# A change to a kernel

A Trainium2 kernel in raw Bass. Each change is traced through the code before it is run; then its result is given, and at the end why.

## The inputs

From the reference program:

~~~python
kernel_name = 'mk_vit_tower_d1_tok_img1024_r4_d382f7'
~~~

The reference program's inputs, by name, type and shape:

~~~text
x: float32 [16, 3, 96, 96]
L0_tok_W: float32 [256, 768]
L0_tok_b: float32 [256]
L0_attn_ln1_w: float32 [256]
L0_attn_ln1_b: float32 [256]
L0_attn_ln2_w: float32 [256]
L0_attn_ln2_b: float32 [256]
L0_attn_att_tmk: float32 [1, 1, 256]
L0_attn_att_tmv: float32 [1, 1, 256]
L0_attn_att_tmr: float32 [1, 1, 256]
L0_attn_time_decay: float32 [256]
L0_attn_time_first: float32 [256]
L0_attn_Wk: float32 [256, 256]
L0_attn_Wv: float32 [256, 256]
L0_attn_Wr: float32 [256, 256]
L0_attn_Wo: float32 [256, 256]
L0_attn_ffn_tmk: float32 [1, 1, 256]
L0_attn_ffn_tmr: float32 [1, 1, 256]
L0_attn_Wkey: float32 [1024, 256]
L0_attn_Wrec: float32 [256, 256]
L0_attn_Wval: float32 [256, 1024]
L0_ffn_w_gate: float32 [768, 256]
L0_ffn_w_up: float32 [768, 256]
L0_ffn_w_down: float32 [256, 768]
~~~

## The kernel

This version passes the check below. Parts that the changes do not touch are left out, as marked.

~~~python
import concourse.bass as bass
from concourse import mybir
from contextlib import ExitStack
P = 128
D = 256
FB = D // P
IMGS, TOK = 16, 36
NT = IMGS * TOK
PATCH = 3 * 16 * 16
PK = PATCH // P
CH = 2
CI = IMGS // CH
CT = NT // CH
TP = TOK + 1
PW = CI * TP
HK = 1024 // P
FF = 768
FK = FF // P
QB = 32
NQB = FF * D // P // QB
LN_EPS = 1e-5
NEG = -1e38
RND = 1.5 * 2.0 ** 23
QMAX = 32767.0
TINY = 1e-12
VECS = ["L0_tok_b", "L0_attn_ln1_w", "L0_attn_ln1_b", "L0_attn_ln2_w", "L0_attn_ln2_b", "L0_attn_att_tmk",
        "L0_attn_att_tmv", "L0_attn_att_tmr", "L0_attn_time_decay", "L0_attn_time_first", "L0_attn_ffn_tmk",
        "L0_attn_ffn_tmr"]
def build(nc, patches_d, vecs_d, wtok_d, wk_d, wv_d, wr_d, wo_d, wrec_d, wkey_d, wval_d, wgate_d, wup_d,
          wdown_d, out_d):
    fp32 = mybir.dt.float32
    ALU = mybir.AluOpType
    ACT = mybir.ActivationFunctionType
    AX = mybir.AxisListType
    ctx = ExitStack()
    with ctx:
        def sb(name, *shape):
            return ctx.enter_context(nc.sbuf_tensor(name, list(shape), fp32))
        def sem(name):
            return ctx.enter_context(nc.semaphore(name))
        patches = sb("patches", P, CH, PK, CT)
        vecs = sb("vecs", P, len(VECS), FB)
        wtok = sb("wtok", P, PK, D)
        wk, wv, wr, wo, wrec = (sb(n, P, FB, D) for n in ("wk", "wv", "wr", "wo", "wrec"))
        wkey = sb("wkey", P, FB, HK * P)
        wval = sb("wval", P, HK, D)
        ffn_raw = sb("ffn_raw", P, 3, FF * D // P)
# ... lines 48 to 54 left out
        mean_w = sb("mean_w", P, P)
# ... lines 56 to 64 left out
        dev = sb("dev", P, FB, NT)
        sq = sb("sq", P, FB, NT)
        lnr = sb("lnr", P, CH, 2, CT)
        x0 = sb("x0", P, FB, NT)
        hn = sb("hn", P, FB, IMGS, TP)
        dm = sb("dm", P, FB, NT)
        xk, xv, xr = (sb(n, P, FB, NT) for n in ("xk", "xv", "xr"))
        hidden = ffn_raw[:, :, :].rearrange("p a b -> p (a b)").rearrange("p (k t) -> p k t", t=NT)
        PT = FB * IMGS * TP
        arena = sb("arena", P, 12 * PT)
        def padded(i, n=1):
            return arena[:, i * PT:(i + n) * PT].rearrange("p (b i t) -> p b i t", i=IMGS, t=TP)
        kp = padded(0)
        pp = padded(1)
        ex = [padded(2 + j) for j in range(4)]
        ex01, ex23 = padded(2, 2), padded(4, 2)
        ev = padded(6)
        aa, bb = padded(7), padded(8)
        def plain(i):
            return arena[:, i * PT:i * PT + FB * NT].rearrange("p (b t) -> p b t", t=NT)
# ... lines 85 to 87 left out
        num, den = sq, dm
        tmp = sb("tmp", P, FB, NT)
        def big(i):
            return arena[:, i * FK * NT:(i + 1) * FK * NT].rearrange("p (k t) -> p k t", t=NT)
# ... lines 92 to 97 left out
        fac = sb("fac", P, 5)
        raw = sb("raw", P, 5)
        ps = ctx.enter_context(nc.psum_tensor("ps", [P, 8, 512], fp32))
        names = (["in_patch%d" % c for c in range(CH)] + ["in_" + n for n in (
            "vecs", "wtok", "wk", "wv", "wr", "wo", "wrec", "wkey", "wval", "ffn0", "ffn1", "ffn2")] + ["stored"])
        dma = {n: sem(n) for n in names}
        zeroed, const_ready, ident_ready = sem("zeroed"), sem("const_ready"), sem("ident_ready")
        wneg_ready, wseg_ready = sem("wneg_ready"), sem("wseg_ready")
# ... lines 106 to 108 left out
        (tok_done, mean_done, var_done, k_done, v_done, r_done, o_done, rec_done, key_done, val_done) = (
            sem(n) for n in ("tok_done", "mean_done", "var_done", "k_done", "v_done", "r_done", "o_done",
                             "rec_done", "key_done", "val_done"))
        gate_done, up_done, down_done = sem("gate_done"), sem("up_done"), sem("down_done")
        h_ready, dev_ready, sq_ready, ln_ready, rstd_ready = (
            sem(n) for n in ("h_ready", "dev_ready", "sq_ready", "ln_ready", "rstd_ready"))
        norm_ready, x0_ready, hn_ready, dm_ready, mix_ready = (
            sem(n) for n in ("norm_ready", "x0_ready", "hn_ready", "dm_ready", "mix_ready"))
        kp_ready, v_ready, z_ready, abs_ready, ea_ready = (
            sem(n) for n in ("kp_ready", "v_ready", "z_ready", "abs_ready", "ea_ready"))
        pp_ready, arg01_ready, arg23_ready, diff_ready, exp01_ready, exp23_ready = (
            sem(n) for n in ("pp_ready", "arg01_ready", "arg23_ready", "diff_ready", "exp01_ready", "exp23_ready"))
        ev_ready, state_ready, n2_ready, part_ready, frac_ready = (
            sem(n) for n in ("ev_ready", "state_ready", "n2_ready", "part_ready", "frac_ready"))
        scaled_ready, lnden_ready, logq_ready, quot_ready, rw_ready = (
# ... lines 124 to 139 left out
        def cols(t, c):
            return t[:, :, c * CT:(c + 1) * CT]
        def imgs(t, c, b=None):
            t = cols(t, c) if b is None else t[:, b, c * CT:(c + 1) * CT]
            return t.rearrange("p b (i t) -> p b i t" if b is None else "p (i t) -> p i t", t=TOK)
        def now(t, c, b=None):
            s = slice(c * CI, (c + 1) * CI)
            return t[:, :, s, 1:TP] if b is None else t[:, b, s, 1:TP]
        def before(t, c, b=None):
            s = slice(c * CI, (c + 1) * CI)
            return t[:, :, s, 0:TOK] if b is None else t[:, b, s, 0:TOK]
        def run(t, c, b):
            return t[:, b, c * CI:(c + 1) * CI, :].rearrange("p i t -> p (i t)")
        def bank(n, count=1):
            return ps[:, n, 0:CT] if count == 1 else ps[:, n:n + count, 0:CT]
        def bank_imgs(n):
            return ps[:, n:n + 2, 0:CT].rearrange("p b (i t) -> p b i t", t=TOK)
        def twice(ap):
            return ap.unsqueeze(1).to_broadcast([P, FB, CT])
        TOKB, MEAN1, VAR1 = (0, 2), (4, 5), (6, 7)
        KB, VB, RB = (0, 6), (2, 0), (4, 2)
        WTB = (4, 5)
        OB, MEAN2, VAR2, RECB, KEYB, VALB = (6, 0), (2, 0), (3, 1), (4, 0), (2, 3), (6, 4)
        MEAN3, VAR3 = (6, 2), (7, 3)
        MEAN, VAR = (MEAN1, MEAN2, MEAN3), (VAR1, VAR2, VAR3)
        MXT, TOPB = 6, 7
        block = ctx.enter_context(nc.Block())
        @block.sync
        def _(sp):
            sp.dma_start(wtok[:, :, :], wtok_d).then_inc(dma["in_wtok"], 16)
            for c in range(CH):
                sp.dma_start(patches[:, c, :, :], patches_d[:, c, :, :]).then_inc(dma["in_patch%d" % c], 16)
            sp.dma_start(wk[:, :, :], wk_d).then_inc(dma["in_wk"], 16)
            sp.dma_start(wv[:, :, :], wv_d).then_inc(dma["in_wv"], 16)
            sp.dma_start(wr[:, :, :], wr_d).then_inc(dma["in_wr"], 16)
            for i, w in enumerate((wgate_d, wup_d, wdown_d)):
                sp.dma_start(ffn_raw[:, i, :], w).then_inc(dma["in_ffn%d" % i], 16)
            sp.dma_start(wo[:, :, :], wo_d).then_inc(dma["in_wo"], 16)
            sp.dma_start(wrec[:, :, :], wrec_d).then_inc(dma["in_wrec"], 16)
            sp.dma_start(wkey[:, :, :], wkey_d).then_inc(dma["in_wkey"], 16)
            sp.dma_start(wval[:, :, :], wval_d).then_inc(dma["in_wval"], 16)
            for c in range(CH):
                for m in range(FB):
                    sp.wait_ge(out_ready, FB * c + m + 1)
                    sp.dma_start(out_d[:, m, c * CT:(c + 1) * CT], x0[:, m, c * CT:(c + 1) * CT])\
                        .then_inc(dma["stored"], 16)
            sp.wait_ge(dma["stored"], 16 * CH * FB)
        @block.gpsimd
        def _(pool):
            pool.memset(ident[:, :], 0.0).then_inc(zeroed, 1)
            pool.memset(mean_w[:, :], 1.0 / D).then_inc(const_ready, 1)
            pool.memset(ones_row[:, :], 1.0).then_inc(const_ready, 1)
            pool.memset(eps1[:, :], LN_EPS).then_inc(const_ready, 1)
            pool.memset(eps2[:, :], LN_EPS * LN_EPS).then_inc(const_ready, 1)
            pool.memset(rnd[:, :], RND).then_inc(const_ready, 1)
            pool.wait_ge(zeroed, 1)
            pool.affine_select(out=ident[:, :], in_=ident[:, :], compare_op=ALU.not_equal, fill=1.0, base=0,
                               pattern=[[-1, P]], channel_multiplier=1).then_inc(ident_ready, 1)
            pool.memset(hn[:, :, :, 0:1], 0.0).then_inc(const_ready, 1)
            pool.memset(kp[:, :, :, 0:1], NEG).then_inc(const_ready, 1)
            for j in (0, 1):
                pool.memset(ex[j][:, :, :, 0:1], 0.0).then_inc(const_ready, 1)
            pool.memset(ev[:, :, :, 0:1], 0.0).then_inc(const_ready, 1)
            pool.memset(wseg[:, :, :, 0:1], NEG).then_inc(const_ready, 1)
            def weights(i):
                w3 = ffn_raw[:, i, :].rearrange("p (n q) -> p n q", q=QB)
                pool.wait_ge(binv_ready, i + 1)
                pool.tensor_tensor(w3, w3, binv[:, i, :].unsqueeze(2).to_broadcast([P, NQB, QB]),
                                   ALU.mult).then_inc(wdiv_ready, 1)
                pool.wait_ge(wround_ready, i + 1)
                pool.tensor_tensor(w3, w3, bmax[:, i, :].unsqueeze(2).to_broadcast([P, NQB, QB]),
                                   ALU.mult).then_inc(wq_ready, 1)
            def bonus(c):
                pool.wait_ge(exp23_ready, c + 1)
                pool.wait_ge(v_ready, c + 1)
                pool.tensor_tensor(imgs(tmp, c), now(ex[3], c), imgs(v, c), ALU.mult).then_inc(n2_ready, 1)
            weights(0)
            weights(1)
            bonus(0)
            weights(2)
            bonus(1)
            def hx(c):
                pool.wait_ge(x1_ready, c + 1)
                pool.tensor_tensor(cols(h, c), cols(h, c), cols(x0, c), ALU.add).then_inc(hx_ready, 1)
            def squares(c):
                for m in range(HK):
                    pool.wait_ge(relu_ready, HK * c + m + 1)
                    t = hidden[:, m, c * CT:(c + 1) * CT]
                    pool.tensor_tensor(t, t, t, ALU.mult).then_inc(hid_ready, 1)
            for c in range(CH):
                hx(c)
                squares(c)
        @block.scalar
        def _(act):
            act.dma_start(vecs[:, :, :], vecs_d).then_inc(dma["in_vecs"], 16)
            act.preload_act_table_set("natural_log_exp_and_others")
            act.wait_ge(dma["in_vecs"], 16)
            act.activation(wneg[:, :], decay, ACT.Exp).then_inc(wneg_ready, 1)
            act.wait_ge(const_ready, 5)
            def embed(c):
                act.wait_ge(tok_done, c + 1)
                for b in range(FB):
                    act.activation(h[:, b, c * CT:(c + 1) * CT], bank(TOKB[c] + b), ACT.Identity,
                                   bias=tok_b[:, b:b + 1]).then_inc(h_ready, 1)
            def square(n, c):
                act.wait_ge(dev_ready, CH * n + c + 1)
                act.activation(cols(sq, c), cols(dev, c), ACT.Square).then_inc(sq_ready, 1)
            def rstd(n, c):
                act.wait_ge(var_done, CH * n + c + 1)
                t = lnr[:, c, 0, :]
                act.activation(t, bank(VAR[n][c]), ACT.Ln, bias=eps1[:, :]).then_inc(ln_ready, 1)
                if n == 0:
                    act.activation(lnr[:, c, 1, :], bank(VAR[n][c]), ACT.Ln, bias=eps2[:, :],
                                   scale=1.0 + LN_EPS).then_inc(ln_ready, 1)
                    t = lnr[:, c, :, :]
                    act.wait_ge(ln_ready, 2 * (c + 1))
                else:
                    act.wait_ge(ln_ready, 2 * CH + CH * (n - 1) + c + 1)
                act.activation(t, t, ACT.Exp, scale=-0.5).then_inc(rstd_ready, 1)
            def affine(n, c):
                act.wait_ge(norm_ready, CH * n + c + 1)
                for b in range(FB):
                    w, o = ((ln1_w, ln1_b), (ln2_w, ln2_b))[n]
                    act.activation(now(hn, c, b), imgs(dev, c, b), ACT.Identity, bias=o[:, b:b + 1],
                                   scale=w[:, b:b + 1]).then_inc(hn_ready, 1)
            def heads(c):
                act.wait_ge(k_done, c + 1)
                act.activation(now(kp, c), bank_imgs(KB[c]), ACT.Copy).then_inc(kp_ready, 1)
                act.wait_ge(v_done, c + 1)
                act.activation(cols(v, c), bank(VB[c], 2), ACT.Copy).then_inc(v_ready, 1)
                act.wait_ge(r_done, c + 1)
                act.activation(cols(z, c), bank(RB[c], 2), ACT.Copy).then_inc(z_ready, 1)
                act.activation(cols(ea, c), bank(RB[c], 2), ACT.Abs).then_inc(abs_ready, 1)
                act.wait_ge(abs_ready, c + 1)
                act.activation(cols(ea, c), cols(ea, c), ACT.Exp, scale=-1.0).then_inc(ea_ready, 1)
            def exps(c):
                for t, asked, done in ((ex01, arg01_ready, exp01_ready), (ex23, arg23_ready, exp23_ready)):
                    act.wait_ge(asked, c + 1)
                    act.activation(now(t, c), now(t, c), ACT.Exp).then_inc(done, 1)
            def lnden(c):
                act.wait_ge(scaled_ready, c + 1)
                act.activation(cols(den, c), cols(den, c), ACT.Ln).then_inc(lnden_ready, 1)
            def quot(c):
                act.wait_ge(logq_ready, c + 1)
                act.activation(cols(den, c), cols(den, c), ACT.Exp).then_inc(quot_ready, 1)
            def weights_out(g0, g1):
                flat = ffn_w[:, :, :].rearrange("p a b -> p (a b)")
                for g in range(g0, g1):
                    act.wait_ge(wt_done, g + 1)
                    act.activation(flat[:, g * 512:(g + 1) * 512], ps[:, WTB[g % 2], :], ACT.Copy)\
                        .then_inc(wt_ready, 1)
            def soft(c):
                act.wait_ge(rec_done, c + 1)
                act.wait_ge(logq_ready, c + 1)
                act.wait_ge(scaled_ready, c + 1)
                act.activation(cols(z, c), bank(RECB[c], 2), ACT.Copy).then_inc(z_ready, 1)
                act.activation(cols(ea, c), bank(RECB[c], 2), ACT.Abs).then_inc(abs_ready, 1)
                act.wait_ge(abs_ready, CH + c + 1)
                act.activation(cols(ea, c), cols(ea, c), ACT.Exp, scale=-1.0).then_inc(ea_ready, 1)
                act.wait_ge(ea_ready, CH + c + 1)
                act.activation(cols(ea, c), cols(ea, c), ACT.Ln, bias=1.0).then_inc(soft_ready, 1)
            def recsig(c):
                act.wait_ge(logsig_ready, c + 1)
                act.activation(cols(ea, c), cols(ea, c), ACT.Exp).then_inc(recsig_ready, 1)
            def relu(c, m):
                act.wait_ge(key_done, HK * c + m + 1)
                if c == 0 and m == 0:
                    act.wait_ge(wt_done, 9)
                act.activation(hidden[:, m, c * CT:(c + 1) * CT], bank(KEYB[m % 2]), ACT.Relu)\
                    .then_inc(relu_ready, 1)
            embed(0)
            embed(1)
            square(0, 0)
            square(0, 1)
            rstd(0, 0)
            rstd(0, 1)
            affine(0, 0)
            affine(0, 1)
            heads(0)
            exps(0)
            heads(1)
            exps(1)
            weights_out(0, 3)
            lnden(0)
            quot(0)
            weights_out(3, 9)
            square(1, 0)
            rstd(1, 0)
            lnden(1)
            quot(1)
            affine(1, 0)
            soft(0)
            recsig(0)
            for m in range(HK):
                relu(0, m)
            square(1, 1)
            rstd(1, 1)
            affine(1, 1)
            soft(1)
            recsig(1)
            for m in range(4):
# ... lines 341 to 352 left out
            def evacuate(dst, done, ready, m):
                for c in range(CH):
                    act.wait_ge(done, CH * m + c + 1)
                    act.activation(dst[:, m, c * CT:(c + 1) * CT], bank((CH * m + c) % 6), ACT.Copy)\
                        .then_inc(ready, 1)
# ... lines 358 to 384 left out
        def _(dve):
            def round_weights(i):
                dve.wait_ge(dma["in_ffn%d" % i], 16)
                w3 = ffn_raw[:, i, :].rearrange("p (n q) -> p n q", q=QB)
                dve.tensor_reduce(bmax[:, i, :], w3, AX.X, ALU.max, apply_absolute_value=True)\
                    .then_inc(bmax_ready, 1)
                dve.wait_ge(bmax_ready, i + 1)
                dve.tensor_scalar(bmax[:, i, :], bmax[:, i, :], 1.0 / 7.0, TINY, ALU.mult, ALU.max)\
                    .then_inc(bscale_ready, 1)
                dve.wait_ge(bscale_ready, i + 1)
                dve.reciprocal(binv[:, i, :], bmax[:, i, :]).then_inc(binv_ready, 1)
            def round_weights2(i):
                dve.wait_ge(wdiv_ready, i + 1)
                dve.tensor_scalar(ffn_raw[:, i, :], ffn_raw[:, i, :], RND, RND, ALU.add, ALU.subtract)\
                    .then_inc(wround_ready, 1)
            def deviation(n, c):
                src = x0 if n == 1 else h
                dve.wait_ge(mean_done, CH * n + c + 1)
                dve.tensor_tensor(cols(dev, c), cols(src, c), twice(bank(MEAN[n][c])), ALU.subtract)\
                    .then_inc(dev_ready, 1)
            def normalise(n, c):
                dve.wait_ge(rstd_ready, CH * n + c + 1)
                if n == 0:
                    dve.tensor_tensor(cols(x0, c), cols(dev, c), twice(lnr[:, c, 0, :]), ALU.mult)\
                        .then_inc(x0_ready, 1)
                    dve.wait_ge(x0_ready, c + 1)
                dve.tensor_tensor(cols(dev, c), cols(dev, c), twice(lnr[:, c, 1 if n == 0 else 0, :]), ALU.mult)\
                    .then_inc(norm_ready, 1)
            def mix(n, c):
                dve.wait_ge(hn_ready, FB * (CH * n + c + 1))
                if n == 1:
                    dve.wait_ge(rw_ready, c + 1)
                dve.tensor_tensor(imgs(dm, c), now(hn, c), before(hn, c), ALU.subtract).then_inc(dm_ready, 1)
                dve.wait_ge(dm_ready, CH * n + c + 1)
                pairs = ((xk, tmk), (xv, tmv), (xr, tmr)) if n == 0 else ((xk, ftmk), (xr, ftmr))
                for dst, m in pairs:
                    for b in range(FB):
                        dve.scalar_tensor_tensor(imgs(dst, c, b), imgs(dm, c, b), m[:, b:b + 1],
                                                 before(hn, c, b), ALU.mult, ALU.add).then_inc(mix_ready, 1)
            def maxima(c):
                dve.wait_ge(kp_ready, c + 1)
                for b in range(FB):
                    dve.tensor_tensor_scan(run(pp, c, b), wseg[:, b, :, :].rearrange("p i t -> p (i t)"),
                                           run(kp, c, b), NEG, ALU.add, ALU.max).then_inc(pp_ready, 1)
                dve.wait_ge(pp_ready, FB * (c + 1))
                for b in range(FB):
                    dve.scalar_tensor_tensor(now(ex[0], c, b), before(pp, c, b), wneg[:, b:b + 1],
                                             now(pp, c, b), ALU.add, ALU.subtract)
                dve.tensor_tensor(now(ex[1], c), now(kp, c), now(pp, c), ALU.subtract).then_inc(arg01_ready, 1)
                for b in range(FB):
                    dve.scalar_tensor_tensor(now(ex[3], c, b), now(kp, c, b), first[:, b:b + 1],
                                             before(pp, c, b), ALU.add, ALU.subtract).then_inc(diff_ready, 1)
                dve.wait_ge(diff_ready, FB * (c + 1) + c)
                dve.tensor_scalar(now(ex[2], c), now(ex[3], c), 0.0, -1.0, ALU.max, ALU.mult)\
                    .then_inc(diff_ready, 1)
                dve.wait_ge(diff_ready, (FB + 1) * (c + 1))
                dve.tensor_scalar(now(ex[3], c), now(ex[3], c), 0.0, None, ALU.min).then_inc(arg23_ready, 1)
            def states(c):
                dve.wait_ge(exp01_ready, c + 1)
                dve.wait_ge(v_ready, c + 1)
                dve.tensor_tensor(now(ev, c), now(ex[1], c), imgs(v, c), ALU.mult).then_inc(ev_ready, 1)
                for b in range(FB):
                    dve.tensor_tensor_scan(run(bb, c, b), run(ex[0], c, b), run(ex[1], c, b), 0.0,
                                           ALU.mult, ALU.add).then_inc(state_ready, 1)
                dve.wait_ge(ev_ready, c + 1)
                for b in range(FB):
                    dve.tensor_tensor_scan(run(aa, c, b), run(ex[0], c, b), run(ev, c, b), 0.0,
                                           ALU.mult, ALU.add).then_inc(state_ready, 1)
            def fraction(c):
                dve.wait_ge(exp23_ready, c + 1)
                dve.wait_ge(state_ready, 2 * FB * (c + 1))
                dve.tensor_tensor(imgs(den, c), now(ex[2], c), before(bb, c), ALU.mult).then_inc(part_ready, 1)
                dve.tensor_tensor(imgs(num, c), now(ex[2], c), before(aa, c), ALU.mult).then_inc(part_ready, 1)
                dve.wait_ge(part_ready, 2 * c + 1)
                dve.tensor_tensor(imgs(den, c), imgs(den, c), now(ex[3], c), ALU.add).then_inc(frac_ready, 1)
                dve.wait_ge(n2_ready, c + 1)
                dve.wait_ge(part_ready, 2 * c + 2)
                dve.tensor_tensor(cols(num, c), cols(num, c), cols(tmp, c), ALU.add).then_inc(frac_ready, 1)
                dve.wait_ge(frac_ready, 2 * c + 1)
                dve.wait_ge(ea_ready, c + 1)
                dve.scalar_tensor_tensor(cols(den, c), cols(ea, c), 1.0, cols(den, c), ALU.add, ALU.mult)\
                    .then_inc(scaled_ready, 1)
            def logq(c):
                dve.wait_ge(lnden_ready, c + 1)
                dve.scalar_tensor_tensor(cols(den, c), cols(z, c), 0.0, cols(den, c), ALU.min, ALU.subtract)\
                    .then_inc(logq_ready, 1)
            def rwkv(c):
                dve.wait_ge(quot_ready, c + 1)
                dve.wait_ge(frac_ready, 2 * c + 2)
                dve.tensor_tensor(cols(xk, c), cols(num, c), cols(den, c), ALU.mult).then_inc(rw_ready, 1)
            def residual(c):
                dve.wait_ge(o_done, c + 1)
                dve.tensor_tensor(cols(x0, c), cols(x0, c), bank(OB[c], 2), ALU.add).then_inc(x1_ready, 1)
            def logsig(c):
                dve.wait_ge(soft_ready, c + 1)
                dve.scalar_tensor_tensor(cols(ea, c), cols(z, c), 0.0, cols(ea, c), ALU.min, ALU.subtract)\
                    .then_inc(logsig_ready, 1)
            def channel_out(c):
                dve.wait_ge(val_done, c + 1)
                dve.wait_ge(recsig_ready, c + 1)
                dve.tensor_tensor(cols(xv, c), cols(ea, c), bank(VALB[c], 2), ALU.mult).then_inc(gated_ready, 1)
                dve.wait_ge(gated_ready, c + 1)
                dve.wait_ge(hx_ready, c + 1)
                dve.tensor_tensor(cols(h, c), cols(h, c), cols(xv, c), ALU.add).then_inc(h2_ready, 1)
            dve.wait_ge(wneg_ready, 1)
            dve.tensor_scalar(wneg[:, :], wneg[:, :], -1.0, None, ALU.mult).then_inc(wneg_ready, 1)
            dve.wait_ge(wneg_ready, 2)
            dve.memset(wseg[:, :, :, 1:TP], 0.0).then_inc(wseg_ready, 1)
            dve.wait_ge(wseg_ready, 1)
            for b in range(FB):
                dve.tensor_scalar(wseg[:, b, :, 1:TP], wseg[:, b, :, 1:TP], wneg[:, b:b + 1], None, ALU.add)\
                    .then_inc(wseg_ready, 1)
            dve.wait_ge(wseg_ready, 1 + FB)
            deviation(0, 0)
            deviation(0, 1)
            round_weights(0)
            normalise(0, 0)
            normalise(0, 1)
            dve.wait_ge(const_ready, 11)
            mix(0, 0)
            mix(0, 1)
            round_weights2(0)
            round_weights(1)
            maxima(0)
            round_weights2(1)
            round_weights(2)
            states(0)
            maxima(1)
            fraction(0)
            round_weights2(2)
            logq(0)
            rwkv(0)
            states(1)
            residual(0)
            deviation(1, 0)
            fraction(1)
            logq(1)
            normalise(1, 0)
            rwkv(1)
            mix(1, 0)
            logsig(0)
            residual(1)
            deviation(1, 1)
            normalise(1, 1)
            mix(1, 1)
            logsig(1)
# ... lines 531 to 542 left out
            def reduce_max(i, count, ready, seen):
                dve.wait_ge(ready, seen)
                dve.tensor_reduce(mx1[:, i:i + 1], mx[:, i, 0:count], AX.X, ALU.max).then_inc(mx1_ready, 1)
            def core_max(i):
                dve.wait_ge(mxt_done, i + 1)
                dve.tensor_reduce(top[0:1, i:i + 1], ps[0:1, MXT, 0:P], AX.X, ALU.max).then_inc(top_ready, 1)
            steps = [0]
            def small(ins):
                steps[0] += 1
                ins.then_inc(scale_step, 1)
                dve.wait_ge(scale_step, steps[0])
            def scale(i, one):
                dve.wait_ge(topb_done, i + 1)
                if one is None:
                    small(dve.tensor_scalar(sc[:, i:i + 1], ps[:, TOPB, 0:1], 1.0 / QMAX, TINY, ALU.mult, ALU.max))
                    dve.reciprocal(fac[:, i:i + 1], sc[:, i:i + 1]).then_inc(scale_ready, 1)
                    return
                small(dve.tensor_scalar(raw[:, i:i + 1], ps[:, TOPB, 0:1], one, 1.0 / QMAX, ALU.mult, ALU.mult))
                small(dve.tensor_scalar(sc[:, i:i + 1], raw[:, i:i + 1], TINY, None, ALU.max))
                small(dve.reciprocal(isc[:, i:i + 1], sc[:, i:i + 1]))
                dve.tensor_scalar(fac[:, i:i + 1], isc[:, i:i + 1], one, None, ALU.mult).then_inc(scale_ready, 1)
# ... lines 564 to 623 left out
            for c in range(CH):
                for m in range(FB):
                    dve.wait_ge(down_done, FB * c + m + 1)
                    s = slice(c * CT, (c + 1) * CT)
                    dve.scalar_tensor_tensor(x0[:, m, s], bank(FB * c + m), sc[:, 4:5], h[:, m, s], ALU.mult,
                                             ALU.add).then_inc(out_ready, 1)
        @block.tensor
        def _(pe):
            def product(dst, w, src, m, c, blocks, rhs=None):
                for k in range(blocks):
                    r = src[:, k, c * CT:(c + 1) * CT] if rhs is None else rhs(k)
                    last = pe.matmul(dst, w[:, k, m * P:(m + 1) * P], r, start=(k == 0), stop=(k == blocks - 1))
                return last
            def embed(c):
                pe.wait_ge(dma["in_patch%d" % c], 16)
                for m in range(FB):
                    last = product(bank(TOKB[c] + m), wtok, None, m, c, PK, lambda k: patches[:, c, k, :])
                last.then_inc(tok_done, 1)
            def spread(dst, src, c):
                for k in range(FB):
                    last = pe.matmul(dst, mean_w[:, :], src[:, k, c * CT:(c + 1) * CT], start=(k == 0),
                                     stop=(k == FB - 1))
                return last
            def project(w, src, banks, done, c):
                for m in range(FB):
                    last = product(bank(banks[c] + m), w, src, m, c, FB)
                last.then_inc(done, 1)
            def heads(c):
                pe.wait_ge(mix_ready, 3 * FB * (c + 1))
                if c == 0:
                    pe.wait_ge(dma["in_wk"], 16)
                    pe.wait_ge(dma["in_wv"], 16)
                    pe.wait_ge(dma["in_wr"], 16)
                    pe.wait_ge(h_ready, FB * CH)
                    pe.wait_ge(dev_ready, CH)
                else:
                    pe.wait_ge(ln_ready, 2 * CH)
                    pe.wait_ge(kp_ready, 1)
                project(wk, xk, KB, k_done, c)
                project(wv, xv, VB, v_done, c)
                if c == 1:
                    pe.wait_ge(v_ready, 1)
                project(wr, xr, RB, r_done, c)
            def weights(i):
                pe.wait_ge(wq_ready, i + 1)
                if i == 0:
                    pe.wait_ge(ident_ready, 1)
                    pe.wait_ge(z_ready, 1)
                    pe.wait_ge(abs_ready, 1)
                kb, mb = (FB, FK) if i < 2 else (FK, FB)
                for g in range(3):
                    n = 3 * i + g
                    if n >= 2:
                        pe.wait_ge(wt_ready, n - 1)
                    for j in range(4):
                        k, m = divmod(4 * g + j, mb)
                        last = pe.transpose(ps[:, WTB[n % 2], j * P:(j + 1) * P],
                                            ffn_raw[:, i, (m * kb + k) * P:(m * kb + k + 1) * P], ident[:, :])
                    last.then_inc(wt_done, 1)
            def wkv_out(c):
                if c == 0:
                    pe.wait_ge(dma["in_wo"], 16)
                pe.wait_ge(kp_ready, CH)
                pe.wait_ge(v_ready, CH)
                pe.wait_ge(rw_ready, c + 1)
                project(wo, xk, OB, o_done, c)
            pe.wait_ge(dma["in_wtok"], 16)
            for c in range(CH):
                embed(c)
            pe.wait_ge(const_ready, 1)
            for c in range(CH):
                pe.wait_ge(h_ready, FB * (c + 1))
                spread(bank(MEAN1[c]), h, c).then_inc(mean_done, 1)
            for c in range(CH):
                pe.wait_ge(sq_ready, c + 1)
                spread(bank(VAR1[c]), sq, c).then_inc(var_done, 1)
            heads(0)
            heads(1)
            weights(0)
            weights(1)
            def norm2(c):
                pe.wait_ge(x1_ready, c + 1)
                if c == 0:
                    pe.wait_ge(z_ready, CH)
                    pe.wait_ge(abs_ready, CH)
                spread(bank(MEAN2[c]), x0, c).then_inc(mean_done, 1)
                pe.wait_ge(sq_ready, CH + c + 1)
                spread(bank(VAR2[c]), sq, c).then_inc(var_done, 1)
            def receptance(c):
                if c == 0:
                    pe.wait_ge(dma["in_wrec"], 16)
                    pe.wait_ge(wt_ready, 9)
                else:
                    pe.wait_ge(dev_ready, CH + 2)
                    pe.wait_ge(ln_ready, 3 * CH)
                pe.wait_ge(mix_ready, 3 * FB * CH + 2 * FB * (c + 1))
                project(wrec, xr, RECB, rec_done, c)
            def keys(c, m0, m1):
                if (c, m0) == (0, 0):
                    pe.wait_ge(dma["in_wkey"], 16)
                    pe.wait_ge(dev_ready, CH + 1)
                    pe.wait_ge(ln_ready, 2 * CH + 1)
                for m in range(m0, m1):
                    n = HK * c + m
                    if n >= 2:
                        pe.wait_ge(relu_ready, n - 1)
                    product(bank(KEYB[m % 2]), wkey, xk, m, c, FB).then_inc(key_done, 1)
            def values(c):
                if c == 0:
                    pe.wait_ge(dma["in_wval"], 16)
                else:
                    pe.wait_ge(z_ready, CH + 1)
                    pe.wait_ge(abs_ready, CH + 1)
                for k in range(HK):
                    pe.wait_ge(hid_ready, HK * c + k + 1)
                    for m in range(FB):
                        last = pe.matmul(bank(VALB[c] + m), wval[:, k, m * P:(m + 1) * P],
                                         hidden[:, k, c * CT:(c + 1) * CT], start=(k == 0), stop=(k == HK - 1))
                last.then_inc(val_done, 1)
            def norm3(c):
                pe.wait_ge(h2_ready, c + 1)
                if c == 1:
                    pe.wait_ge(relu_ready, HK * CH)
                spread(bank(MEAN3[c]), h, c).then_inc(mean_done, 1)
                pe.wait_ge(sq_ready, 2 * CH + c + 1)
                spread(bank(VAR3[c]), sq, c).then_inc(var_done, 1)
            wkv_out(0)
            weights(2)
            norm2(0)
            receptance(0)
            keys(0, 0, HK)
            wkv_out(1)
            norm2(1)
            values(0)
            receptance(1)
            keys(1, 0, 4)
# ... lines 760 to 763 left out
            def spread_max(i):
                pe.wait_ge(mx1_ready, i + 1)
                if i == 0:
                    pe.wait_ge(dev_ready, 3 * CH)
                    pe.wait_ge(ln_ready, 4 * CH)
                    pe.wait_ge(const_ready, 2)
                else:
                    pe.wait_ge(scale_ready, i)
                pe.transpose(ps[0:1, MXT, 0:P], mx1[:, i:i + 1], ident[:, :]).then_inc(mxt_done, 1)
                pe.wait_ge(top_ready, i + 1)
                pe.matmul(ps[:, TOPB, 0:1], ones_row[0:1, :], top[0:1, i:i + 1], start=True, stop=True)\
                    .then_inc(topb_done, 1)
            def expand(w, done, ready, before_ready):
                for m in range(FK):
                    for c in range(CH):
                        n = CH * m + c
                        if n < 6 and before_ready is not None:
                            pe.wait_ge(before_ready, CH * FK - 6 + n + 1)
                        if n >= 6:
                            pe.wait_ge(ready, n - 5)
                        if m == 0 and w is wgate:
                            pe.wait_ge(xq_ready, c + 1)
                        product(bank(n % 6), w, xk, m, c, FB).then_inc(done, 1)
# ... lines 787 to 802 left out
def kernel(**inputs):
# ... lines 804 to 806 left out
    def inner(w):
        return w.reshape(-1, P, w.shape[1]).transpose(1, 0, 2)
    def outer(w):
        return w.reshape(-1, P, w.shape[1]).transpose(1, 0, 2).reshape(P, -1)
# ... lines 811 to 824 left out
    for name, a in arrays.items():
        feeds[name + "_dram"] = np.ascontiguousarray(a)
        args.append(nc.dram_tensor(name + "_dram", a.shape, mybir.dt.float32, kind="ExternalInput").ap())
    out = nc.dram_tensor("out_dram", (P, FB, NT), mybir.dt.float32, kind="ExternalOutput").ap()
# ... lines 829 to 833 left out
~~~

## The check

Each version is built for the chip and then run in the instruction-level simulator with its race detector on. The run must end, and the outputs must be finite and agree with the reference within bounds. A version can fail by a data race, a semaphore race, a deadlock, NaN or inf, wrong values, a read of memory that it has not written, or a refusal by the build. The simulator fills memory that was never written with NaN and refuses most reads of bytes that still belong to an earlier tile. The race detector takes semaphore waits and drains, with what follows from them, as order. Queue order serves between TensorE's matmuls and transposes, except in the row-tile case below; on another engine it does not order a compute instruction's write after an earlier compute instruction's read, whatever the distance. It also counts as data races, when nothing orders them, two engines on one PSUM bank and 32-partition quadrant, reads included; two matmuls from different row tiles of one tiling mode into one bank and quadrant; and two Pool instructions in which different Q7 cores both read or both write the same 16 partitions, the cores being counted from each operand's start partition. A wait on an engine's compute instruction covers its earlier compute instructions. Most reads of SBUF or PSUM bytes last written under another tensor's name are refused, padding included.

## Change 1, to the kernel above

~~~diff
--- before.py
+++ after.py
@@ -8,6 +8,8 @@
 NT = IMGS * TOK
 PATCH = 3 * 16 * 16
 PK = PATCH // P
+WARM = 12
+PIECES = 3
 CH = 2
 CI = IMGS // CH
 CT = NT // CH
@@ -98,8 +100,9 @@
         fac = sb("fac", P, 5)
         raw = sb("raw", P, 5)
         ps = ctx.enter_context(nc.psum_tensor("ps", [P, 8, 512], fp32))
-        names = (["in_patch%d" % c for c in range(CH)] + ["in_" + n for n in (
-            "vecs", "wtok", "wk", "wv", "wr", "wo", "wrec", "wkey", "wval", "ffn0", "ffn1", "ffn2")] + ["stored"])
+        names = (["in_patch0_%d" % j for j in range(PIECES)] + ["in_wtok%d" % j for j in range(PIECES)]
+                 + ["in_patch1"] + ["in_" + n for n in (
+            "vecs", "wk", "wv", "wr", "wo", "wrec", "wkey", "wval", "ffn0", "ffn1", "ffn2")] + ["stored"])
         dma = {n: sem(n) for n in names}
         zeroed, const_ready, ident_ready = sem("zeroed"), sem("const_ready"), sem("ident_ready")
         wneg_ready, wseg_ready = sem("wneg_ready"), sem("wseg_ready")
@@ -116,8 +119,9 @@
             sem(n) for n in ("norm_ready", "x0_ready", "hn_ready", "dm_ready", "mix_ready"))
         kp_ready, v_ready, z_ready, abs_ready, ea_ready = (
             sem(n) for n in ("kp_ready", "v_ready", "z_ready", "abs_ready", "ea_ready"))
-        pp_ready, arg01_ready, arg23_ready, diff_ready, exp01_ready, exp23_ready = (
-            sem(n) for n in ("pp_ready", "arg01_ready", "arg23_ready", "diff_ready", "exp01_ready", "exp23_ready"))
+        pp_ready, arg01_ready, arg2_ready, arg3_ready, diff_ready, exp01_ready, exp23_ready = (
+            sem(n) for n in ("pp_ready", "arg01_ready", "arg2_ready", "arg3_ready", "diff_ready", "exp01_ready", "exp23_ready"))
+        num_ready = sem("num_ready")
         ev_ready, state_ready, n2_ready, part_ready, frac_ready = (
             sem(n) for n in ("ev_ready", "state_ready", "n2_ready", "part_ready", "frac_ready"))
         scaled_ready, lnden_ready, logq_ready, quot_ready, rw_ready = (
@@ -166,14 +170,17 @@
         block = ctx.enter_context(nc.Block())
         @block.sync
         def _(sp):
-            sp.dma_start(wtok[:, :, :], wtok_d).then_inc(dma["in_wtok"], 16)
-            for c in range(CH):
-                sp.dma_start(patches[:, c, :, :], patches_d[:, c, :, :]).then_inc(dma["in_patch%d" % c], 16)
+            for j in range(PIECES):
+                s = slice(j * PK // PIECES, (j + 1) * PK // PIECES)
+                sp.dma_start(wtok[:, s, :], wtok_d[:, s, :]).then_inc(dma["in_wtok%d" % j], 16)
+                sp.dma_start(patches[:, 0, s, :], patches_d[:, 0, s, :]).then_inc(dma["in_patch0_%d" % j], 16)
+            sp.dma_start(ffn_raw[:, 0, :], wgate_d).then_inc(dma["in_ffn0"], 16)
+            sp.dma_start(patches[:, 1, :, :], patches_d[:, 1, :, :]).then_inc(dma["in_patch1"], 16)
+            sp.dma_start(ffn_raw[:, 1, :], wup_d).then_inc(dma["in_ffn1"], 16)
             sp.dma_start(wk[:, :, :], wk_d).then_inc(dma["in_wk"], 16)
             sp.dma_start(wv[:, :, :], wv_d).then_inc(dma["in_wv"], 16)
             sp.dma_start(wr[:, :, :], wr_d).then_inc(dma["in_wr"], 16)
-            for i, w in enumerate((wgate_d, wup_d, wdown_d)):
-                sp.dma_start(ffn_raw[:, i, :], w).then_inc(dma["in_ffn%d" % i], 16)
+            sp.dma_start(ffn_raw[:, 2, :], wdown_d).then_inc(dma["in_ffn2"], 16)
             sp.dma_start(wo[:, :, :], wo_d).then_inc(dma["in_wo"], 16)
             sp.dma_start(wrec[:, :, :], wrec_d).then_inc(dma["in_wrec"], 16)
             sp.dma_start(wkey[:, :, :], wkey_d).then_inc(dma["in_wkey"], 16)
@@ -213,10 +220,19 @@
                 pool.wait_ge(exp23_ready, c + 1)
                 pool.wait_ge(v_ready, c + 1)
                 pool.tensor_tensor(imgs(tmp, c), now(ex[3], c), imgs(v, c), ALU.mult).then_inc(n2_ready, 1)
+                pool.wait_ge(n2_ready, c + 1)
+                pool.wait_ge(part_ready, 2 * c + 2)
+                pool.tensor_tensor(cols(num, c), cols(num, c), cols(tmp, c), ALU.add).then_inc(num_ready, 1)
+            def outer_norm(c):
+                pool.wait_ge(rstd_ready, c + 1)
+                pool.tensor_tensor(cols(x0, c), cols(dev, c), twice(lnr[:, c, 0, :]), ALU.mult)\
+                    .then_inc(x0_ready, 1)
             weights(0)
             weights(1)
+            outer_norm(0)
+            outer_norm(1)
+            weights(2)
             bonus(0)
-            weights(2)
             bonus(1)
             def hx(c):
                 pool.wait_ge(x1_ready, c + 1)
@@ -237,8 +253,8 @@
             act.activation(wneg[:, :], decay, ACT.Exp).then_inc(wneg_ready, 1)
             act.wait_ge(const_ready, 5)
             def embed(c):
-                act.wait_ge(tok_done, c + 1)
                 for b in range(FB):
+                    act.wait_ge(tok_done, FB * c + b + 1)
                     act.activation(h[:, b, c * CT:(c + 1) * CT], bank(TOKB[c] + b), ACT.Identity,
                                    bias=tok_b[:, b:b + 1]).then_inc(h_ready, 1)
             def square(n, c):
@@ -260,7 +276,7 @@
                 act.wait_ge(norm_ready, CH * n + c + 1)
                 for b in range(FB):
                     w, o = ((ln1_w, ln1_b), (ln2_w, ln2_b))[n]
-                    act.activation(now(hn, c, b), imgs(dev, c, b), ACT.Identity, bias=o[:, b:b + 1],
+                    act.activation(now(hn, c, b), imgs(tmp if n == 0 else dev, c, b), ACT.Identity, bias=o[:, b:b + 1],
                                    scale=w[:, b:b + 1]).then_inc(hn_ready, 1)
             def heads(c):
                 act.wait_ge(k_done, c + 1)
@@ -272,10 +288,16 @@
                 act.activation(cols(ea, c), bank(RB[c], 2), ACT.Abs).then_inc(abs_ready, 1)
                 act.wait_ge(abs_ready, c + 1)
                 act.activation(cols(ea, c), cols(ea, c), ACT.Exp, scale=-1.0).then_inc(ea_ready, 1)
-            def exps(c):
-                for t, asked, done in ((ex01, arg01_ready, exp01_ready), (ex23, arg23_ready, exp23_ready)):
-                    act.wait_ge(asked, c + 1)
-                    act.activation(now(t, c), now(t, c), ACT.Exp).then_inc(done, 1)
+            def exps01(c):
+                act.wait_ge(arg01_ready, c + 1)
+                act.activation(now(ex01, c), now(ex01, c), ACT.Exp).then_inc(exp01_ready, 1)
+            def exps23(c):
+                act.wait_ge(diff_ready, FB * (c + 1))
+                act.activation(now(ex[2], c), now(ex[3], c), ACT.Relu).then_inc(arg2_ready, 1)
+                act.wait_ge(arg2_ready, c + 1)
+                act.activation(now(ex[3], c), now(ex[3], c), ACT.Relu, scale=-1.0).then_inc(arg3_ready, 1)
+                act.wait_ge(arg3_ready, c + 1)
+                act.activation(now(ex23, c), now(ex23, c), ACT.Exp, scale=-1.0).then_inc(exp23_ready, 1)
             def lnden(c):
                 act.wait_ge(scaled_ready, c + 1)
                 act.activation(cols(den, c), cols(den, c), ACT.Ln).then_inc(lnden_ready, 1)
@@ -308,33 +330,36 @@
                 act.activation(hidden[:, m, c * CT:(c + 1) * CT], bank(KEYB[m % 2]), ACT.Relu)\
                     .then_inc(relu_ready, 1)
             embed(0)
+            square(0, 0)
+            rstd(0, 0)
             embed(1)
-            square(0, 0)
+            affine(0, 0)
             square(0, 1)
-            rstd(0, 0)
             rstd(0, 1)
-            affine(0, 0)
             affine(0, 1)
             heads(0)
-            exps(0)
+            exps01(0)
+            exps23(0)
             heads(1)
-            exps(1)
+            exps01(1)
+            exps23(1)
             weights_out(0, 3)
             lnden(0)
             quot(0)
-            weights_out(3, 9)
+            weights_out(3, 6)
+            lnden(1)
             square(1, 0)
+            quot(1)
             rstd(1, 0)
-            lnden(1)
-            quot(1)
+            weights_out(6, 9)
             affine(1, 0)
+            square(1, 1)
+            rstd(1, 1)
             soft(0)
             recsig(0)
+            affine(1, 1)
             for m in range(HK):
                 relu(0, m)
-            square(1, 1)
-            rstd(1, 1)
-            affine(1, 1)
             soft(1)
             recsig(1)
             for m in range(4):
@@ -404,11 +429,8 @@
                     .then_inc(dev_ready, 1)
             def normalise(n, c):
                 dve.wait_ge(rstd_ready, CH * n + c + 1)
-                if n == 0:
-                    dve.tensor_tensor(cols(x0, c), cols(dev, c), twice(lnr[:, c, 0, :]), ALU.mult)\
-                        .then_inc(x0_ready, 1)
-                    dve.wait_ge(x0_ready, c + 1)
-                dve.tensor_tensor(cols(dev, c), cols(dev, c), twice(lnr[:, c, 1 if n == 0 else 0, :]), ALU.mult)\
+                dst = tmp if n == 0 else dev
+                dve.tensor_tensor(cols(dst, c), cols(dev, c), twice(lnr[:, c, 1 if n == 0 else 0, :]), ALU.mult)\
                     .then_inc(norm_ready, 1)
             def mix(n, c):
                 dve.wait_ge(hn_ready, FB * (CH * n + c + 1))
@@ -434,11 +456,6 @@
                 for b in range(FB):
                     dve.scalar_tensor_tensor(now(ex[3], c, b), now(kp, c, b), first[:, b:b + 1],
                                              before(pp, c, b), ALU.add, ALU.subtract).then_inc(diff_ready, 1)
-                dve.wait_ge(diff_ready, FB * (c + 1) + c)
-                dve.tensor_scalar(now(ex[2], c), now(ex[3], c), 0.0, -1.0, ALU.max, ALU.mult)\
-                    .then_inc(diff_ready, 1)
-                dve.wait_ge(diff_ready, (FB + 1) * (c + 1))
-                dve.tensor_scalar(now(ex[3], c), now(ex[3], c), 0.0, None, ALU.min).then_inc(arg23_ready, 1)
             def states(c):
                 dve.wait_ge(exp01_ready, c + 1)
                 dve.wait_ge(v_ready, c + 1)
@@ -457,10 +474,7 @@
                 dve.tensor_tensor(imgs(num, c), now(ex[2], c), before(aa, c), ALU.mult).then_inc(part_ready, 1)
                 dve.wait_ge(part_ready, 2 * c + 1)
                 dve.tensor_tensor(imgs(den, c), imgs(den, c), now(ex[3], c), ALU.add).then_inc(frac_ready, 1)
-                dve.wait_ge(n2_ready, c + 1)
-                dve.wait_ge(part_ready, 2 * c + 2)
-                dve.tensor_tensor(cols(num, c), cols(num, c), cols(tmp, c), ALU.add).then_inc(frac_ready, 1)
-                dve.wait_ge(frac_ready, 2 * c + 1)
+                dve.wait_ge(frac_ready, c + 1)
                 dve.wait_ge(ea_ready, c + 1)
                 dve.scalar_tensor_tensor(cols(den, c), cols(ea, c), 1.0, cols(den, c), ALU.add, ALU.mult)\
                     .then_inc(scaled_ready, 1)
@@ -470,7 +484,7 @@
                     .then_inc(logq_ready, 1)
             def rwkv(c):
                 dve.wait_ge(quot_ready, c + 1)
-                dve.wait_ge(frac_ready, 2 * c + 2)
+                dve.wait_ge(num_ready, c + 1)
                 dve.tensor_tensor(cols(xk, c), cols(num, c), cols(den, c), ALU.mult).then_inc(rw_ready, 1)
             def residual(c):
                 dve.wait_ge(o_done, c + 1)
@@ -495,36 +509,36 @@
                 dve.tensor_scalar(wseg[:, b, :, 1:TP], wseg[:, b, :, 1:TP], wneg[:, b:b + 1], None, ALU.add)\
                     .then_inc(wseg_ready, 1)
             dve.wait_ge(wseg_ready, 1 + FB)
+            round_weights(0)
+            round_weights(1)
+            round_weights2(0)
             deviation(0, 0)
+            normalise(0, 0)
+            dve.wait_ge(const_ready, 11)
+            round_weights2(1)
+            mix(0, 0)
             deviation(0, 1)
-            round_weights(0)
-            normalise(0, 0)
+            round_weights(2)
             normalise(0, 1)
-            dve.wait_ge(const_ready, 11)
-            mix(0, 0)
             mix(0, 1)
-            round_weights2(0)
-            round_weights(1)
             maxima(0)
-            round_weights2(1)
-            round_weights(2)
             states(0)
             maxima(1)
             fraction(0)
-            round_weights2(2)
+            states(1)
             logq(0)
             rwkv(0)
-            states(1)
+            fraction(1)
             residual(0)
+            logq(1)
             deviation(1, 0)
-            fraction(1)
-            logq(1)
+            rwkv(1)
+            round_weights2(2)
             normalise(1, 0)
-            rwkv(1)
+            residual(1)
             mix(1, 0)
+            deviation(1, 1)
             logsig(0)
-            residual(1)
-            deviation(1, 1)
             normalise(1, 1)
             mix(1, 1)
             logsig(1)
@@ -634,10 +648,15 @@
                     r = src[:, k, c * CT:(c + 1) * CT] if rhs is None else rhs(k)
                     last = pe.matmul(dst, w[:, k, m * P:(m + 1) * P], r, start=(k == 0), stop=(k == blocks - 1))
                 return last
-            def embed(c):
-                pe.wait_ge(dma["in_patch%d" % c], 16)
-                for m in range(FB):
-                    last = product(bank(TOKB[c] + m), wtok, None, m, c, PK, lambda k: patches[:, c, k, :])
+            def embed(c, m):
+                for k in range(PK):
+                    if c == 0 and m == 0 and k * PIECES % PK == 0:
+                        pe.wait_ge(dma["in_wtok%d" % (k * PIECES // PK)], 16)
+                        pe.wait_ge(dma["in_patch0_%d" % (k * PIECES // PK)], 16)
+                    if c == 1 and m == 0 and k == 0:
+                        pe.wait_ge(dma["in_patch1"], 16)
+                    last = pe.matmul(bank(TOKB[c] + m), wtok[:, k, m * P:(m + 1) * P], patches[:, c, k, :],
+                                     start=(k == 0), stop=(k == PK - 1))
                 last.then_inc(tok_done, 1)
             def spread(dst, src, c):
                 for k in range(FB):
@@ -649,20 +668,25 @@
                     last = product(bank(banks[c] + m), w, src, m, c, FB)
                 last.then_inc(done, 1)
             def heads(c):
-                pe.wait_ge(mix_ready, 3 * FB * (c + 1))
                 if c == 0:
                     pe.wait_ge(dma["in_wk"], 16)
+                    pe.wait_ge(h_ready, FB * CH)
+                else:
+                    pe.wait_ge(ln_ready, 2 * CH)
+                pe.wait_ge(mix_ready, 3 * FB * c + FB)
+                project(wk, xk, KB, k_done, c)
+                if c == 0:
                     pe.wait_ge(dma["in_wv"], 16)
+                else:
+                    pe.wait_ge(kp_ready, 1)
+                pe.wait_ge(mix_ready, 3 * FB * c + 2 * FB)
+                project(wv, xv, VB, v_done, c)
+                if c == 0:
                     pe.wait_ge(dma["in_wr"], 16)
-                    pe.wait_ge(h_ready, FB * CH)
                     pe.wait_ge(dev_ready, CH)
                 else:
-                    pe.wait_ge(ln_ready, 2 * CH)
-                    pe.wait_ge(kp_ready, 1)
-                project(wk, xk, KB, k_done, c)
-                project(wv, xv, VB, v_done, c)
-                if c == 1:
                     pe.wait_ge(v_ready, 1)
+                pe.wait_ge(mix_ready, 3 * FB * (c + 1))
                 project(wr, xr, RB, r_done, c)
             def weights(i):
                 pe.wait_ge(wq_ready, i + 1)
@@ -687,26 +711,36 @@
                 pe.wait_ge(v_ready, CH)
                 pe.wait_ge(rw_ready, c + 1)
                 project(wo, xk, OB, o_done, c)
-            pe.wait_ge(dma["in_wtok"], 16)
-            for c in range(CH):
-                embed(c)
-            pe.wait_ge(const_ready, 1)
-            for c in range(CH):
+            def warm(count):
+                for _ in range(count):
+                    pe.matmul(ps[:, 7, 0:P], mean_w[:, :], mean_w[:, :], start=True, stop=True)
+            def mean1(c):
                 pe.wait_ge(h_ready, FB * (c + 1))
                 spread(bank(MEAN1[c]), h, c).then_inc(mean_done, 1)
-            for c in range(CH):
+            def var1(c):
                 pe.wait_ge(sq_ready, c + 1)
                 spread(bank(VAR1[c]), sq, c).then_inc(var_done, 1)
+            pe.wait_ge(const_ready, 1)
+            warm(WARM)
+            embed(0, 0)
+            embed(0, 1)
+            embed(1, 0)
+            mean1(0)
+            embed(1, 1)
+            var1(0)
+            mean1(1)
+            var1(1)
             heads(0)
             heads(1)
             weights(0)
             weights(1)
-            def norm2(c):
+            def mean2(c):
                 pe.wait_ge(x1_ready, c + 1)
                 if c == 0:
                     pe.wait_ge(z_ready, CH)
                     pe.wait_ge(abs_ready, CH)
                 spread(bank(MEAN2[c]), x0, c).then_inc(mean_done, 1)
+            def var2(c):
                 pe.wait_ge(sq_ready, CH + c + 1)
                 spread(bank(VAR2[c]), sq, c).then_inc(var_done, 1)
             def receptance(c):
@@ -747,13 +781,16 @@
                 spread(bank(MEAN3[c]), h, c).then_inc(mean_done, 1)
                 pe.wait_ge(sq_ready, 2 * CH + c + 1)
                 spread(bank(VAR3[c]), sq, c).then_inc(var_done, 1)
+            weights(2)
             wkv_out(0)
-            weights(2)
-            norm2(0)
+            mean2(0)
+            wkv_out(1)
+            var2(0)
+            mean2(1)
             receptance(0)
-            keys(0, 0, HK)
-            wkv_out(1)
-            norm2(1)
+            keys(0, 0, 2)
+            var2(1)
+            keys(0, 2, HK)
             values(0)
             receptance(1)
             keys(1, 0, 4)
~~~

### Trace

1. The hunks, in order.
 - Constants `WARM`, `PIECES`; DMA semaphores for three pieces of `wtok` and of patch 0; `arg2_ready`, `arg3_ready`, `num_ready` added and `arg23_ready` dropped.
 - SP: loads in pieces, ffn0 and ffn1 earlier, ffn2 after `wr`.
 - Pool: `bonus` gains the `num` addition; `outer_norm` writes `x0`; `weights(2)` moves ahead of `bonus(0)`.
 - ACT: per-block `tok_done`, `affine(0, c)` reads `tmp`, `exps` splits into two with Relu steps, new order.
 - DVE: `normalise(0, c)` writes `tmp`; the clamps and the `num` addition go; new order with `round_weights2(2)` after `rwkv(1)`.
 - PE: warm matmuls in bank 7, `embed(c, m)`, finer waits in `heads`, split norms, `weights(2)` before `wkv_out(0)`, and keys split at 2.

2. Do the loads match their waits? PK = 6 and PIECES = 3 give slices 0:2, 2:4, 4:6. In `embed(0, 0)`, `k * PIECES % PK == 0` holds at k = 0, 2, 4, giving indices 0, 1, 2. Each wait asks 16 on its own semaphore, which the Trainium skill's DMA page ("DMA: Bandwidth & Descriptors") gives as the count at which all data has landed. `embed(1, 0)` waits for `in_patch1`, and all `wtok` waits are already passed. Closed.

3. Warm matmuls: `ps[:, 7, 0:P]` reads `mean_w`, the first Pool const memset, after `const_ready` 1. The next use of bank 7 is VAR1[1] by PE, in queue order, with `start=True`. No other engine touches bank 7 in between.

4. `tok_done`: increments come for (0,0), (0,1), (1,0), (1,1), giving 1 to 4; ACT waits `FB * c + b + 1`, also 1 to 4. TOKB banks are 0, 1 and 2, 3. MEAN1 banks 4, 5 and VAR1 banks 6, 7 are separate. `mean1(0)` asks `h_ready` 2 and `mean1(1)` asks 4, after `embed(1, 1)`. ACT `rstd(0, 0)` stands before `embed(1)`, while PE has `embed(1, 1)` before `var1(0)`; PE's embed needs nothing from ACT, so no cycle arises there.

5. `tmp` and `x0`: `normalise(0, c)` writes `tmp` from `dev`; `affine` waits `norm_ready` c + 1, then reads it. `outer_norm(c)` waits `rstd_ready` c + 1, which follows Ln, `var_done`, `sq_ready` and `dev_ready`, so `dev` and both rows of `lnr` are complete. `bonus(c)` rewrites `tmp` after `exp23_ready` c + 1, an ACT instruction later than both affines. These accesses are ordered.

6. `heads(0)`: banks 0, 1 and 2, 3 are free at `h_ready` 4; banks 4, 5 at `dev_ready` 2. `mix_ready` 2, 4, 6 follow the order xk, xv, xr. `heads(1)`: banks 6, 7 at `ln_ready` 4, banks 0, 1 at `kp_ready` 1, banks 2, 3 at `v_ready` 1; mix counts are 8, 10, 12. Closed.

7. `exps23`: `diff_ready` is now incremented only twice per c, so the waits are 2 and 4. Relu(x) goes to `ex[2]`, then Relu(-x) to `ex[3]` after `arg2_ready`; Exp with scale -1 gives exp(-max(x,0)) and exp(min(x,0)), matching the removed clamps. The Exp waits `arg3_ready`, which covers both. Only `now` columns of `ex[2]` are read. Operands are fp32 SBUF and legal for ACT.

8. DVE order up to the middle: `round_weights(0)`, `round_weights(1)`, `round_weights2(0)` (`wdiv_ready` 1, from Pool after `binv_ready` 1), then `deviation(0, 0)`, `normalise(0, 0)`, and `round_weights2(1)`. Pool `weights(0)` passes at `wround_ready` 1; `weights(1)` divides at `binv_ready` 2 and finishes at `wround_ready` 2. Pool then runs `outer_norm(0)` and `outer_norm(1)`. DVE goes on: `mix(0, 0)`, `deviation(0, 1)`, `round_weights(2)`, `normalise(0, 1)`, `mix(0, 1)`. All of these have what they need.

9. Can Pool leave `weights(2)`? Its first multiply waits `binv_ready` 3, supplied by `round_weights(2)`, and brings `wdiv_ready` to 3. The second does `pool.wait_ge(wround_ready, i + 1)`, that is 3. The third increment of `wround_ready` is only in `round_weights2(2)`. In the new DVE order that call stands after `maxima(0)`, `states(0)`, `maxima(1)`, `fraction(0)`, `states(1)`, `logq(0)`, `rwkv(0)`, `fraction(1)`, `residual(0)`, `logq(1)`, `deviation(1, 0)`, `rwkv(1)`.

10. Does any of these need Pool work placed behind `weights(2)`? `fraction(0)` no longer waits for `n2_ready`; it needs `exp23_ready` 1, `state_ready` 4, `part_ready` 1, `frac_ready` 1 and `ea_ready` 1, all reachable. `states(1)` needs `exp01_ready` 2 and `v_ready` 2, reachable. `logq(0)` needs `lnden_ready` 1; ACT first does `weights_out(0, 3)`, fed by PE `weights(0)` at `wq_ready` 1, reachable. `rwkv(0)` then waits `dve.wait_ge(num_ready, c + 1)`, that is 1. `num_ready` is first incremented at the end of `bonus(0)`, and the Pool list reads `weights(2)`, `bonus(0)`, `bonus(1)`.

11. So Pool waits at `wround_ready` 3 (value 2) for DVE, and DVE waits at `num_ready` 1 (value 0) for Pool. Each increment lies behind the other engine's blocked wait. No timing changes this.

12. PE has a second cycle. `weights(2)` now precedes `wkv_out(0)` and waits `wq_ready` 3, hence `wround_ready` 3. DVE `residual(0)` waits `o_done` 1 from `wkv_out(0)`, and it precedes `round_weights2(2)`. Even with Pool's order reversed, this cycle would remain. ACT stops as well, at `weights_out(6, 9)` at the latest.

13. Could a race be met sooner? `fraction(0)` writes `den`, which is `dm`; its earlier readers in `mix(0, 0)` are behind `mix_ready`, the heads and `exp23_ready`. `num` is `sq`, read by PE `var1` before `var_done`. `weights(0)` and `weights(1)` use banks 4, 5 after `z_ready` 1, `abs_ready` 1 and then `wt_ready` n - 1. Nothing unordered appears before the stall.

14. The later bank moves: `mean2(1)` in bank 0 waits `x1_ready` 2, and `keys(0, 0, 2)` in banks 2, 3 waits `dev_ready` 3 and `ln_ready` 5. They are ordered, though never reached. The left-out semaphore lines and DVE lines 531 to 542 come outside this stretch and cannot move the printed calls.

15. Weighing: the Pool/DVE cycle at `wround_ready` 3 against `num_ready` 1 is certain on every schedule and is met first; the PE/DVE cycle through `o_done` 1 backs it up. The forecast is a deadlock.

Verdict before the run: it deadlocks (chance of passing: 2 in 100).

### Result

The version deadlocked.

~~~text
DeadlockException: Deadlock detected!
simulate(): machine quiescent with 19 timeline(s) still parked — deadlock:
  core 0 I-111: parked on SemWait { wait: SyncWait { sync_type: semaphore, id: 128, ant_name: Some("wround_ready"), wait_mode: sem_ge_imm, wait_value: Some(3), wait_reg: None }, receive_overhead_ns: 35 }
  core 0 I-246: parked on SemWait { wait: SyncWait { sync_type: semaphore, id: 173, ant_name: Some("scaled_ready"), wait_mode: sem_ge_imm, wait_value: Some(2), wait_reg: None }, receive_overhead_ns: 8 }
[cut]
~~~

## Trying a fix

Steps 11 and 12 found it: `wround_ready` 3 is Pool's wait; `scaled_ready` 2, ACT's in `lnden(1)`, is downstream; the rest is cut. `round_weights2(2)` must precede `rwkv(0)`. The same slip: PE's `weights(2)` needs `wt_ready` 7 before `wkv_out(0)`, but `weights_out(6, 9)` follows `square(1, 0)`.

~~~diff
--- before.py
+++ after.py
@@ -347,10 +347,9 @@
             lnden(0)
             quot(0)
-            weights_out(3, 6)
+            weights_out(3, 9)
             lnden(1)
             square(1, 0)
             quot(1)
             rstd(1, 0)
-            weights_out(6, 9)
             affine(1, 0)
             square(1, 1)
@@ -526,4 +525,5 @@
             maxima(1)
             fraction(0)
+            round_weights2(2)
             states(1)
             logq(0)
@@ -534,5 +534,4 @@
             deviation(1, 0)
             rwkv(1)
-            round_weights2(2)
             normalise(1, 0)
             residual(1)
~~~

After `fraction(0)`, `round_weights2(2)` needs only `wdiv_ready` 3, so Pool reaches `bonus(0)` and PE gets `wq_ready` 3. `weights_out(3, 9)` drains PE's transposes with nothing from `wkv_out(0)`. `residual` gets Pool's `x0` through `num_ready`, `rw_ready` and `o_done`. The moves of banks 0 to 7 through `keys(0, 2, HK)` look ordered. Left-out lines, and a race the stall hid, remain the risk; a pass is likely. Chance of passing: 85 in 100.

The patched version passed the check.

The run confirms that all the deadlocks are gone; the patched version was not run on a chip. It cures the fault, but no run tested either move alone. "`round_weights2(2)` must precede `rwkv(0)`" holds only for this Pool order: `weights(2)` after `bonus(1)` on Pool and after `var2(0)` on PE is an untried alternative. Given up are the late rounding and `lnden(1)`, `square(1, 0)`, `quot(1)` and `rstd(1, 0)` ahead of `weights_out(6, 9)`.

## Why change 1 failed

The deciding rule comes from the code: each engine passes its waits in the order written, so two waits whose increments stand behind each other never pass. Before the change, `bonus(0)` stood ahead of `weights(2)` on Pool, so the `n2_ready` 1 that `fraction(0)` waited for, and with it `rwkv(0)`, needed nothing queued behind the second multiply of `weights(2)`.

A chip would hang too: the Trainium skill's page "Debugging Trainium Hangs" names an unsatisfiable set of semaphore waits as a cause of kernel hangs.

The trace in hindsight. The forecast was right, and steps 9 to 11 decided it. The printed wait of Pool confirms one side; the DVE wait is not shown, so that side comes from the code.

The trace missed the further cycle between PE `weights(2)` at n = 8 and ACT's `square(1, 0)`, placed ahead of `weights_out(6, 9)`.

Step 12's second cycle is real in the code. The patched version keeps that PE order but lacks the cycle, because `round_weights2(2)` now precedes `states(1)` and so `residual(0)`.

To carry over. When work moves between engines or a call list is reordered, follow every new wait (here `num_ready`) to its increment. Then check that no wait ahead of that increment needs, directly or through other engines, an increment queued behind the new wait. Do the same for the old waits that moved or whose increments moved (here `wt_ready` and `wround_ready`).
